# A change to a kernel

A Trainium2 kernel in raw Bass. Each change is traced through the code before it is run; then its result is given, and at the end why.

## The inputs

The reference program's inputs, by name, type and shape:

~~~text
x: float32 [2, 512, 128]
ctx_768: float32 [2, 154, 96]
mask_1x1xSxS2_bk0: bool [1, 1, 512, 154]
L0_xattn_ln_gamma: float32 [128]
L0_xattn_ln_beta: float32 [128]
L0_xattn_Wq: float32 [128, 1024]
L0_xattn_Wkv: float32 [96, 2048]
L0_xattn_Wo: float32 [1024, 128]
L0_xattn_bo: float32 [128]
L0_ffn_gate_w: float32 [8, 128]
L0_ffn_up_w: float32 [8, 128, 128]
L0_ffn_up_b: float32 [8, 128]
L0_ffn_down_w: float32 [8, 128, 128]
L0_ffn_down_b: float32 [8, 128]
L0_ffn_sh_up_w: float32 [128, 128]
L0_ffn_sh_up_b: float32 [128]
L0_ffn_sh_down_w: float32 [128, 128]
L0_ffn_sh_down_b: float32 [128]
L1_xattn_Wq: float32 [128, 512]
L1_xattn_Wk: float32 [96, 512]
L1_xattn_Wv: float32 [96, 512]
L1_xattn_Wo: float32 [512, 128]
L1_xattn_bo: float32 [128]
L1_ffn_Wq: float32 [128, 128]
L1_ffn_Wk: float32 [128, 128]
L1_ffn_Wv: float32 [128, 128]
L1_ffn_Wo: float32 [128, 128]
L1_ffn_g1: float32 [128]
L1_ffn_b1: float32 [128]
L1_ffn_g2: float32 [128]
L1_ffn_b2: float32 [128]
L1_ffn_Wg: float32 [128, 8]
L1_ffn_W1: float32 [8, 128, 64]
L1_ffn_W2: float32 [8, 64, 128]
~~~

## The kernel

This version passes the check below. Parts that the changes do not touch are left out, as marked.

~~~python
import struct
from contextlib import ExitStack
import concourse.bass as bass
from concourse import mybir
F32 = mybir.dt.float32
BF16 = mybir.dt.bfloat16
U32 = mybir.dt.uint32
ALU = mybir.AluOpType
ACT = mybir.ActivationFunctionType
AX = mybir.AxisListType
P = 128
EPS = 1e-5
MINUS_ONES = struct.unpack("<f", bytes([0x80, 0xBF] * 2))[0]
BLOCKED = -float(2.0 ** 100)
def build(nc, t, out):
    B, S, D = t["x"].shape
    _, T, C = t["ctx_768"].shape
    QT = S // P
    R = T - P
    STRIP = 32
    G4 = 4
    DH = 64
    H0 = t["L0_xattn_Wq"].shape[1] // DH
    H1 = t["L1_xattn_Wq"].shape[1] // DH
    E = t["L0_ffn_up_w"].shape[0]
    HS, DS = 16, 8
    XSCALE = float(DH) ** -0.5
    SSCALE = float(DS) ** -0.5
    EH = t["L1_ffn_W1"].shape[2]
    CHUNKS = [(c, min(P, G4 * T - c), list(range(c // T, (min(c + P, G4 * T) - 1) // T + 1)))
              for c in range(0, G4 * T, P)]
    BLOCKS = [(k, h) for k, (_, _, hs) in enumerate(CHUNKS) for h in hs]
    FIRST = [BLOCKS.index((k, hs[0])) for k, (_, _, hs) in enumerate(CHUNKS)]
    assert (B, S, D, DH, QT) == (2, 512, 128, 64, 4) and R <= STRIP and HS * DS == D and 2 * EH == P
    ctx = ExitStack()
    with ctx:
        def sb(name, shape, dt=F32):
            return ctx.enter_context(nc.sbuf_tensor(name, shape, dt))
        def sem(name):
            return ctx.enter_context(nc.semaphore(name))
        class Room:
            def __init__(self, tensor):
                self.tensor, self.used = tensor, 0
            def take(self, n, dt=F32):
                v = self.tensor[:, self.used:self.used + n]
                self.used += n
                return v if dt is F32 else v.bitcast(dt)
        NPT = 16
        PT = sb("PT", [P, NPT, S])
        m = Room(PT[:, 10:NPT, :].rearrange("p c s -> p (c s)"))
        x = sb("x", [P, B, QT, D])
        OT_ = sb("OT", [P, (H0 // 2 + 1) * S])
        xh = sb("xh", [P, B, QT, D])
        xT = sb("xT", [P, B, S])
        ident = sb("ident", [P, P])
        identb = sb("identb", [P, P], BF16)
        rows = sb("rows", [16, P])
        cols = sb("cols", [P, 16])
        bo = sb("bo", [P, 3, D])
        mhalf = sb("mhalf", [P, 16])
        stats = sb("stats", [P, B, QT, 6])
        mv = sb("mv", [P, B, QT, 2])
        ve = sb("ve", [P, B, QT])
        rstd = sb("rstd", [P, B, QT])
        v2 = sb("v2", [P, B, QT])
        r2 = sb("r2", [P, B, QT])
        ctxm = m.take(B * C).rearrange("p (b c) -> p b c", b=B)
        ctxr = m.take(B * C).rearrange("p (b c) -> p b c", b=B)[0:STRIP]
        ctxT = m.take(B * G4 * T).rearrange("p (b r k) -> p b r k", b=B, r=G4)
        masku = m.take(QT * T // 4, mybir.dt.uint8).rearrange("p (q k) -> p q k", q=QT)
        maskb = m.take(QT * T // 2, BF16).rearrange("p (q k) -> p q k", q=QT)
        Wqk = m.take(2 * D).rearrange("p (i d) -> p i d", i=2)
        maskf = OT_[:, 0:QT * T].rearrange("p (q k) -> p q k", q=QT)
        allow = sb("allow", [P, QT, 4])
        own = sb("own", [P, len(BLOCKS)])
        class Layer:
            pass
        xa = []
        for n, H in enumerate((H0, H1)):
            a = Layer()
            a.n, a.H, a.G = n, H, H // G4
            words = H * DH + H // 2 * D + H // 2 * B * T + 2 * 2 * S
            words += B * H // G4 * len(BLOCKS) * DH
            if n == 0:
                self_words = (B + 3 + 2 + B * HS // 4 + B * HS // 4) * S
                words = max(words + 2 * (E + 1) * P, self_words) + B * QT * HS * STRIP
            a.words = words
            a.space = sb(f"space{n}", [P, words])
            m = Room(a.space)
            a.Wk = sb(f"Wk{n}", [P, H * DH])
            a.Wv = sb(f"Wv{n}", [P, H * DH])
            a.Wq = m.take(H * DH)
            a.Wo = m.take(H // 2 * D).rearrange("p (c d) -> p c d", d=D)
            a.KT = m.take(H // 2 * B * T).rearrange("p (c b k) -> p c b k", c=H // 2, b=B)
            a.QT = m.take(2 * 2 * S).rearrange("p (u c s) -> p u c s", u=2, c=2)
            a.VB = m.take(B * a.G * len(BLOCKS) * DH).rearrange("p (b g k d) -> p b g k d", b=B, g=a.G, d=DH)
            if n == 0:
                upw = m.take((E + 1) * P).rearrange("p (e h) -> p e h", h=P)
                dnw = m.take((E + 1) * D).rearrange("p (e d) -> p e d", d=D)
            xa.append(a)
        OT = OT_[:, :].rearrange("p (c s) -> p c s", s=S)
        spare = sb("spare", [P, 2 * QT * G4 * DH])
        PQ_SLOTS = 6
        first_slots = PT[:, 5:10, :].rearrange("p c s -> p (c s)")
        def pq(n, u, q):
            i = (QT * u + q) % PQ_SLOTS
            w = G4 * T
            return first_slots[:, i * w:(i + 1) * w] if i < 4 else spare[:, (i - 4) * w:(i - 3) * w]
        def hidden(n, b):
            if n == b:
                return PT[:, 0:E + 1, :]
            return OT if n == 0 else OT[:, B:, :]
# ... lines 113 to 132 left out
        iota = sb("iota", [P, E])
        iotai = sb("iotai", [P, E], mybir.dt.int32)
        oh = sb("oh", [P, B, QT, 2, E])
        comb = sb("comb", [P, B, QT, E])
# ... lines 137 to 141 left out
        m = Room(xa[0].space)
        y = m.take(B * QT * D).rearrange("p (b q d) -> p b q d", b=B, q=QT)
        qk = [[m.take(S // 2, BF16) for _ in range(3)] for _ in range(2)]
        qkr = m.take(2 * S).rearrange("p (i s) -> p i s", i=2)
        stackq = [m.take(HS // 2 * S // 2, BF16).rearrange("p (c s) -> p c s", s=S) for _ in range(B)]
        stackk = [m.take(HS // 2 * S // 2, BF16).rearrange("p (c s) -> p c s", s=S) for _ in range(B)]
        TERMS = 6 * DS
        wide_v = QT * HS * STRIP
        m.used = xa[0].words - B * wide_v
        VS = [m.take(wide_v) for _ in range(B)]
        VS = [v.rearrange("p (q h d) -> p q h d", q=QT, h=HS) for v in VS]
        m = Room(spare)
        OS = m.take(2 * S).rearrange("p (i s) -> p i s", i=2)
        On = m.take(QT * HS * DS).rearrange("p (q h d) -> p q h d", q=QT, h=HS)
        zs = sb("zs", [P, 2, QT, G4])
        scratch = nc.dram_tensor("parts_scratch", [B, 2, 6, P, S], BF16).ap()
        pS = [ctx.enter_context(nc.psum_tensor(f"pS{i}", [P, 1024], F32)) for i in range(2)]
        pT = [ctx.enter_context(nc.psum_tensor(f"pT{i}", [P, 512], F32)) for i in range(2)]
        pC = [ctx.enter_context(nc.psum_tensor(f"pC{i}", [P, 512], F32)) for i in range(2)]
        BANK = {f"{r}{i}": b[i] for r, b in (("S", pS), ("T", pT), ("C", pC)) for i in range(2)}
        FULL = {n: sem(f"{n}_full") for n in BANK}
        FREE = {n: sem(f"{n}_free") for n in BANK}
        RING = {"S": ("S0", "S1"), "T": ("T0", "T1"), "C": ("C0", "C1"), "W": ("T0", "T1", "C1"), "A": ("C0",)}
        uses = {r: 0 for r in RING}
        turns = {n: 0 for n in BANK}
        at = {}
        W = {k: sem(f"ld_{k}") for k in ("x0", "x1", "ctx", "rows", "mask", "Wq0", "Wk0", "Wv0", "Wo0", "bo", "gate",
                                         "upw", "dnw", "Wq1", "Wk1", "Wv1", "Wo1", "Wg", "Ws", "W1", "W2")}
        ident_ready = sem("ident_ready")
        consts = sem("consts")
        ctx_ready = sem("ctx_ready")
        ctx_pads = sem("ctx_pads")
        wv_pads = sem("wv_pads")
        p_ready = sem("p_ready")
        nm_ready = sem("nm_ready")
        stats_ready = sem("stats_ready")
        rstd_ready = sem("rstd_ready")
        xh_ready = sem("xh_ready")
        xb_ready = sem("xb_ready")
        mask_ready = sem("mask_ready")
        allow_ready = sem("allow_ready")
        mp_ready = sem("mp_ready")
        lg_ready = sem("lg_ready")
        ex_ready = sem("ex_ready")
        rounded = [sem("q_rounded"), sem("k_rounded")]
        thirds = [sem("q_thirds"), sem("k_thirds")]
        cparts_ready = sem("cparts_ready")
        kpads_ready = sem("kpads_ready")
# ... lines 190 to 195 left out
        stored = sem("stored")
        chain = {e: sem(f"{e}_chain") for e in ("dve", "act", "pool")}
        links = dict.fromkeys(chain, 0)
        block = ctx.enter_context(nc.Block())
        units = [[(b, g) for b in range(B) for g in range(H // G4)] for H in (H0, H1, HS)]
        AHEAD = units[1].index((1, H1 // G4 - 1))
        PARKS = (3, 4)
        STACK_LOADS = 4
        def filled(eng, key):
            bank, turn = at[key]
            eng.wait_ge(FULL[bank], turn + 1)
            return BANK[bank]
        def freed(key):
            return FREE[at[key][0]]
        def taken(eng, key):
            eng.wait_ge(freed(key), at[key][1] + 1)
        def link(eng, name, ins):
            links[name] += 1
            ins.then_inc(chain[name], 1)
            eng.wait_ge(chain[name], links[name])
        @block.tensor
        def _(pe):
            mm = nc.tensor.matmul
            tr = nc.tensor.transpose
            def claim(ring, key):
                bank = RING[ring][uses[ring] % len(RING[ring])]
                assert key not in at, key
                at[key] = (bank, turns[bank])
                if turns[bank]:
                    pe.wait_ge(FREE[bank], turns[bank])
                uses[ring] += 1
                turns[bank] += 1
                return BANK[bank]
            def warm(ring, count):
                bank = RING[ring][uses[ring] % len(RING[ring])]
                if turns[bank]:
                    pe.wait_ge(FREE[bank], turns[bank])
                for _ in range(count):
                    mm(BANK[bank][:, 0:S].rearrange("p (q k) -> p q k", q=QT), identb[:, :],
                       identb[:, :].unsqueeze(1).broadcast_to([P, QT, P]), start=True, stop=True)
            def full(key):
                return FULL[at[key][0]]
            def xt(stage, b, ring="C"):
                pe.wait_ge(xh_ready, stage * B + b + 1)
                ps = claim(ring, ("xT", stage, b))
                for q in range(QT):
                    last = tr(ps[:, q * P:(q + 1) * P], xh[:, b, q, :], ident[:, :])
                last.then_inc(full(("xT", stage, b)), 1)
            def context():
                pe.wait_ge(ident_ready, 1)
                pe.wait_ge(W["ctx"], 32)
                ps = claim("T", "ctxT")
                for b in range(B):
                    tr(ps[0:C, b * T:b * T + P], ctxm[:, b, :], ident[:, :])
                    last = tr(ps[0:C, b * T + P:(b + 1) * T], ctxr[0:R, b, :], ident[0:R, 0:R])
                last.then_inc(full("ctxT"), 1)
            def columns():
                pe.wait_ge(W["rows"], 16 * 8)
                ps = claim("C", "cols")
                tr(ps[:, 0:15], rows[0:15, :], ident[0:15, 0:15]).then_inc(full("cols"), 1)
                pe.wait_ge(W["gate"], 16)
                ps = claim("C", "gateT")
                tr(ps[:, 0:E], gwr[:, :], ident[0:E, 0:E]).then_inc(full("gateT"), 1)
            def keysT(a):
                n = a.n
                pe.wait_ge(W[f"Wk{n}"], 16)
                pe.wait_ge(ctx_ready, 1)
                pe.wait_ge(ctx_pads, n + 1)
                for c in range(a.H // 2):
                    ps = claim("C", ("kT", n, c))
                    mm(ps[:, 0:B * T].rearrange("p (b k) -> p b k", b=B), a.Wk[:, c * P:(c + 1) * P],
                       ctxT[:, :, 0, :], start=True, stop=True).then_inc(full(("kT", n, c)), 1)
            def queries(a, u):
                n, uu = a.n, units[a.n]
# ... lines 270 to 276 left out
                for c in range(2):
                    ps = claim("T", ("q", n, u, c))
                    mm(ps[:, :], a.Wq[:, (2 * g + c) * P:(2 * g + c + 1) * P], xT[:, b, :],
                       start=True, stop=True).then_inc(full(("q", n, u, c)), 1)
            def context_values(a, b, ks):
                n = a.n
                if b == 0 and ks[0] == 0:
                    pe.wait_ge(W[f"Wv{n}"], 16)
                    pe.wait_ge(wv_pads, n + 1)
                    taken(pe, "ctxT")
                wv = a.Wv[:, :].rearrange("c (g j d) -> c g j d", j=G4, d=DH)
                for k in ks:
                    c0, size, hs = CHUNKS[k]
                    ps = claim("C", ("v", n, b, k))
                    o = ps[0:size, 0:a.G * len(hs) * DH].rearrange("p (g j d) -> p g j d", g=a.G, d=DH)
                    mm(o, ctxT[:, b, :, :].rearrange("c r k -> c (r k)")[:, c0:c0 + size],
                       wv[:, :, hs[0]:hs[-1] + 1, :], start=True, stop=True).then_inc(full(("v", n, b, k)), 1)
            def scores(a, u, q):
                n, uu = a.n, units[a.n]
                if u == len(uu):
                    return
                b, g = uu[u]
                if q == 0:
                    if n == 0 and u == 0:
                        pe.wait_ge(mask_ready, 1)
                    for i in range(2):
                        taken(pe, ("kT", n, 2 * g + i))
                        taken(pe, ("q", n, u, i))
                ps = claim("S", ("s", n, u, q))
                if n == 0:
                    for e in range(2):
                        mm(ps[:, 512 * e:512 * e + 2 * T].rearrange("p (j k) -> p j k", j=2),
                           identb[:, :], maskb[:, q, :].unsqueeze(1).broadcast_to([P, 2, T]),
                           start=True, stop=False, skip_group_check=True)
                for i in range(2):
                    for e in range(2):
                        r = slice(DH * e, DH * (e + 1))
                        last = mm(ps[:, 512 * e + T * i:512 * e + T * (i + 1)], a.QT[r, u % 2, i, q * P:(q + 1) * P],
                                  a.KT[r, 2 * g + i, b, :], start=(n == 1), stop=True, skip_group_check=True)
                last.then_inc(full(("s", n, u, q)), 1)
            def cross(a, ahead=None):
                n, uu = a.n, units[a.n]
                def turn(u):
                    pe.wait_ge(p_ready, QT * (n * len(units[0]) + u + 1))
                    for k, (c0, size, hs) in enumerate(CHUNKS):
                        ps = claim("TTCTC"[k], ("pt", n, u, k))
                        for q in range(QT):
                            last = tr(ps[0:size, q * P:(q + 1) * P], pq(n, u, q)[:, c0:c0 + size], ident[:, :])
                        last.then_inc(full(("pt", n, u, k)), 1)
                def values(u, c):
                    b, g = uu[u]
                    pair = {2 * c, 2 * c + 1}
# ... lines 329 to 332 left out
                    ps = claim("C", ("o", n, u, c))
                    parts_ = sorted(((k, sorted(pair & set(hs))) for k, (_, _, hs) in enumerate(CHUNKS)
                                     if pair & set(hs)), key=lambda e: -len(e[1]))
                    for i, (k, hs) in enumerate(parts_):
                        size, block = CHUNKS[k][1], BLOCKS.index((k, hs[0]))
                        last = mm(ps[DH * (hs[0] - 2 * c):DH * (hs[-1] - 2 * c + 1), :],
                                  a.VB[0:size, b, g, block:block + len(hs), :].rearrange("p j d -> p (j d)"),
                                  PT[0:size, k, :], start=(i == 0), stop=(i == len(parts_) - 1),
                                  skip_group_check=True)
                    last.then_inc(full(("o", n, u, c)), 1)
                def project(u):
                    b, g = uu[u]
                    pe.wait_ge(W[f"Wo{n}"], 16)
                    taken(pe, ("o", n, u, 1))
                    ps = claim("C", ("proj", n, b))
                    for q in range(QT):
                        for c in range(a.H // 2):
                            last = mm(ps[:, q * D:(q + 1) * D], OT[:, c, q * P:(q + 1) * P], a.Wo[:, c, :],
                                      start=(c == 0), stop=(c == a.H // 2 - 1))
                    last.then_inc(full(("proj", n, b)), 1)
# ... lines 353 to 387 left out
            def gate(n, b, ring="C"):
                taken(pe, ("xT", 1 + 3 * n, b))
                if n == 0:
                    taken(pe, "gateT")
                else:
                    pe.wait_ge(W["Wg"], 16)
                ps = claim(ring, ("gate", n, b))
                for q in range(QT):
                    last = mm(ps[:, q * E:(q + 1) * E], xT[:, b, q * P:(q + 1) * P],
                              gateT[:, :] if n == 0 else Wg[:, :], start=True, stop=True)
                last.then_inc(full(("gate", n, b)), 1)
            def up(n, b, e):
                if e == 0:
                    pe.wait_ge(W["upw"] if n == 0 else W["W1"], 32 if n == 0 else 16)
                if n == 0:
                    ps = claim("T", ("up", n, b, e))
                    last = mm(ps[:, :], upw[:, e, :], xT[:, b, :], start=True, stop=True)
                else:
                    ps = claim("S", ("up", n, b, e))
                    for i in range(2):
                        w = W1[:, 4 * e + 2 * i:4 * e + 2 * i + 2, :].rearrange("p e h -> p (e h)")
                        last = mm(ps[:, S * i:S * (i + 1)], w, xT[:, b, :], start=True, stop=True)
                last.then_inc(full(("up", n, b, e)), 1)
            def weight_rows(n, b, ring="C"):
                pe.wait_ge(cparts_ready, B * n + b + 1)
                ps = claim(ring, ("cT", n, b))
                for q in range(QT):
                    last = tr(ps[0:3 * E, q * 64:(q + 1) * 64].bitcast(BF16),
                              cparts[:, b, q, :, :].rearrange("p a e -> p (a e)"), identb[:, :])
                last.then_inc(full(("cT", n, b)), 1)
                if n == 0:
                    ps = claim("C", ("combT", b))
                    for q in range(QT):
                        last = tr(ps[0:E, q * P:(q + 1) * P], comb[:, b, q, :], ident[:, :])
                    last.then_inc(full(("combT", b)), 1)
# ... lines 423 to 519 left out
            def self_in(b):
# ... lines 521 to 524 left out
                for i in range(2):
                    ps = claim("C", ("qk", b, i))
                    mm(ps[:, :], Wqk[:, i, :], xT[:, b, :],
                       start=True, stop=True).then_inc(full(("qk", b, i)), 1)
                ps = claim("C", ("vs", b))
                for q in range(QT):
# ... lines 531 to 533 left out
            def self_attention():
# ... lines 535 to 550 left out
                def values(u, kt, pv):
                    b, g = uu[u]
                    taken(pe, ("sst", u, kt, G4 - 1))
                    for j in range(G4):
                        last = mm(pv[STRIP * j:STRIP * (j + 1), :], VS[b][:, kt, G4 * g + j, :],
                                  PT[:, (4 * kt + j) % NPT, :], start=(kt == 0), stop=(kt == QT - 1))
                    last.then_inc(full(("spv", u)) if kt == QT - 1 else p_used, 1)
                def maxima(u):
                    pe.wait_ge(mp_ready, u + 1)
                    ps = claim("W", ("smT", u))
                    for q in range(QT):
                        last = tr(ps[0:8, q * 64:(q + 1) * 64].bitcast(BF16),
                                  mparts[:, u % 2, q, :, :].rearrange("p a h -> p (a h)"), identb[:, :])
                    last.then_inc(full(("smT", u)), 1)
                def back(u):
                    taken(pe, ("spv", u))
                    ps = claim("A", ("sO", u))
                    for q in range(QT):
                        last = tr(ps[:, q * P:(q + 1) * P], OS[:, u % 2, q * P:(q + 1) * P], ident[:, :])
                    last.then_inc(full(("sO", u)), 1)
                def row_outT(b):
                    taken(pe, ("sO", b * G + G - 1))
                    ps = claim("W", ("onT", b))
                    for q in range(QT):
                        last = tr(ps[:, q * P:(q + 1) * P], On[:, q, :, :].rearrange("p h d -> p (h d)"), ident[:, :])
                    last.then_inc(full(("onT", b)), 1)
                def row_project(b):
                    taken(pe, ("onT", b))
                    ps = claim("S", ("sproj", b))
                    for q in range(QT):
                        last = mm(ps[:, q * D:(q + 1) * D], OT[:, b, q * P:(q + 1) * P], Ws[:, 3, :],
                                  start=True, stop=True)
                    last.then_inc(full(("sproj", b)), 1)
# ... lines 584 to 594 left out
                for u in range(len(uu)):
# ... lines 596 to 599 left out
                    for kt in range(QT):
                        for j in range(G4):
                            c, r = (G4 * g + j) // 2, slice(64 * (j % 2), 64 * (j % 2) + TERMS + 2)
                            ps = claim("W", ("sst", u, kt, j))
                            mm(ps[:, :], stackk[b][r, c, kt * P:(kt + 1) * P], stackq[b][r, c, :],
                               start=True, stop=True).then_inc(full(("sst", u, kt, j)), 1)
                            if j == 1:
                                score_pair()
# ... lines 608 to 642 left out
        def _(act):
            A = nc.scalar
            cp = A.copy
            def xt(stage, b):
                ps = filled(act, ("xT", stage, b))
                if stage in (0, 3, 4):
                    c = {0: 0, 3: 2, 4: 4}[stage]
                    if (stage, b) == (0, 0):
                        taken(act, "cols")
                    A.activation(xT[:, b, :], ps[:, :], ACT.Identity, bias=cols[:, c + 1:c + 2],
                                 scale=cols[:, c:c + 1]).then_inc(freed(("xT", stage, b)), 1)
                else:
                    cp(xT[:, b, :], ps[:, :]).then_inc(freed(("xT", stage, b)), 1)
            def keysT(a):
                for c in range(0, a.H // 2, 2):
                    ps = filled(act, ("kT", a.n, c))
                    A.activation(a.KT[:, c, :, :].rearrange("p b k -> p (b k)"), ps[:, 0:B * T], ACT.Copy,
                                 scale=XSCALE).then_inc(freed(("kT", a.n, c)), 1)
            def queries(a, u):
                if u >= len(units[a.n]):
                    return
                b, g = units[a.n][u]
                if g == 0:
                    xt(2 * a.n, b)
                    if (a.n, u) == (0, 0):
                        context_values(a, 0, (4,))
                ps = filled(act, ("q", a.n, u, 0))
                cp(a.QT[:, u % 2, 0, :], ps[:, :]).then_inc(freed(("q", a.n, u, 0)), 1)
            def context_values(a, b, ks):
                n = a.n
                for k in ks:
                    c0, size, hs = CHUNKS[k]
                    ps = filled(act, ("v", n, b, k))
                    v = ps[0:size, 0:a.G * len(hs) * DH].rearrange("p (g j d) -> p g j d", g=a.G, d=DH)
                    for j in range(len(hs)):
                        last = A.activation(a.VB[0:size, b, :, FIRST[k] + j, 0:DH], v[:, :, j, :], ACT.Copy,
                                            scale=own[0:size, FIRST[k] + j:FIRST[k] + j + 1])
                    last.then_inc(freed(("v", n, b, k)), 1)
# ... lines 681 to 698 left out
                def copy_chunk(u, k):
                    size = CHUNKS[k][1]
                    ps = filled(act, ("pt", n, u, k))
                    cp(PT[0:size, k, :], ps[0:size, :]).then_inc(freed(("pt", n, u, k)), 1)
                def outputs(u, c):
                    ps = filled(act, ("o", n, u, c))
                    cp(OT[:, 2 * uu[u][1] + c, :], ps[:, :]).then_inc(freed(("o", n, u, c)), 1)
                def exponentials(u, q0, q1):
                    if u == len(uu):
                        return
                    for q in range(q0, q1):
                        ps = filled(act, ("s", n, u, q))
                        act.wait_ge(nm_ready, QT * (n * len(units[0]) + u) + q + 1)
                        for j in range(G4):
                            c = 512 * (j % 2) + T * (j // 2)
                            last = A.activation(pq(n, u, q)[:, j * T:(j + 1) * T], ps[:, c:c + T], ACT.Exp,
                                                bias=nm[:, u % 2, q, j:j + 1],
                                                accum_out=z[:, u % 2, q, j:j + 1])
                        last.then_inc(freed(("s", n, u, q)), 1)
# ... lines 718 to 745 left out
            def gate(n, b):
                act.wait_ge(lg_ready, B * n + b + 1)
                A.activation(ex[:, b, :, :], ex[:, b, :, :], ACT.Exp).then_inc(ex_ready, 1)
            def up(n, b, e):
                ps = filled(act, ("up", n, b, e))
                if n == 0:
                    A.activation(hidden(n, b)[:, e, :], ps[:, :], ACT.Silu, bias=cols[:, 6 + e:7 + e]).then_inc(freed(("up", n, b, e)), 1)
                else:
                    A.activation(hidden(n, b)[:, 2 * e:2 * e + 2, :].rearrange("p e s -> p (e s)"), ps[:, :],
                                 ACT.Relu).then_inc(freed(("up", n, b, e)), 1)
            def weight_rows(n, b):
                ps = filled(act, ("cT", n, b))
                cp(cT[:, b, :], ps[0:3 * E, 0:256].bitcast(BF16)).then_inc(freed(("cT", n, b)), 1)
                if n == 0:
                    ps = filled(act, ("combT", b))
                    cp(combT[:, b, :], ps[0:E, :]).then_inc(freed(("combT", b)), 1)
            def ffn0():
                for b in range(B):
                    xt(1, b)
                    if b == 1:
                        gate(0, 0)
                        gate(0, 1)
                    for e in range(E + 1):
                        up(0, b, e)
                weight_rows(0, 0)
                weight_rows(0, 1)
                queries(xa[1], 0)
            def ffn1_first(u, kt):
                u -= len(units[2]) - 3
                if (u, kt) == (0, 0):
                    xt(4, 0)
                if (u, kt) == (0, 2):
                    up(1, 0, 0)
                if (u, kt) == (0, 3):
                    gate(1, 0)
                    up(1, 0, 1)
                if (u, kt) == (1, 1):
                    weight_rows(1, 0)
            def ffn1_last():
                xt(4, 1)
                gate(1, 1)
                for e in range(2):
                    up(1, 1, e)
                weight_rows(1, 1)
            def self_attention():
                uu, G = units[2], HS // G4
                def maxima(u):
                    ps = filled(act, ("smT", u))
                    if u >= 2:
                        act.wait_ge(mrow_ready, 16 * 4 * (u - 1))
                    cp(mT[:, u % 2, :], ps[0:8, 0:256].bitcast(BF16)).then_inc(freed(("smT", u)), 1)
                def back(u):
                    ps = filled(act, ("spv", u))
                    cp(OS[:, u % 2, :], ps[:, :]).then_inc(freed(("spv", u)), 1)
                def row_outT(b):
                    ps = filled(act, ("onT", b))
                    cp(OT[:, b, :], ps[:, :]).then_inc(freed(("onT", b)), 1)
# ... lines 803 to 826 left out
            act.dma_start(ctxr[0:R, :, :], t["ctx_768"][:, P:T, :].rearrange("b k c -> k b c")).then_inc(W["ctx"], 16)
            act.dma_start(xa[0].Wk[0:C, :], t["L0_xattn_Wkv"][:, 0:H0 * DH]).then_inc(W["Wk0"], 16)
            act.dma_start(xa[0].Wv[0:C, :], t["L0_xattn_Wkv"][:, H0 * DH:2 * H0 * DH]).then_inc(W["Wv0"], 16)
            ps = filled(act, "ctxT")
            rows_ = ps[0:C, 0:B * T].rearrange("c (b k) -> c b k", b=B)
            cp(ctxT[0:C, :, 0, :], rows_).then_inc(ctx_ready, 1)
            cp(ctxT[0:C, :, 1:G4, :], rows_.unsqueeze(2).broadcast_to([C, B, G4 - 1, T])).then_inc(freed("ctxT"), 1)
            keysT(xa[0])
            ps = filled(act, "cols")
# ... lines 836 to 844 left out
        def _(dve):
            V = nc.vector
            tt = V.tensor_tensor
            def seq(ins):
                link(dve, "dve", ins)
            def statistics(stage, b):
                src = y if stage == 4 else x
                if stage == 0:
                    dve.wait_ge(W[f"x{b}"], 16)
                for q in range(QT):
                    ins = V.bn_stats(stats[:, b, q, :], src[:, b, q, :])
                seq(ins)
                for q in range(QT):
                    ins = V.bn_aggr(mv[:, b, q, :], stats[:, b, q, :])
                ins.then_inc(stats_ready, 1)
# ... lines 860 to 872 left out
            def keysT(a, cs):
                for c in cs:
                    ps = filled(dve, ("kT", a.n, c))
                    V.tensor_scalar(a.KT[:, c, :, :].rearrange("p b k -> p (b k)"), ps[:, 0:B * T], XSCALE, None,
                                    ALU.mult).then_inc(freed(("kT", a.n, c)), 1)
            def queries(a, u):
                if u >= len(units[a.n]):
                    return
                ps = filled(dve, ("q", a.n, u, 1))
                V.tensor_copy(a.QT[:, u % 2, 1, :], ps[:, :]).then_inc(freed(("q", a.n, u, 1)), 1)
            def context_values(a, b, ks):
                for k in ks:
                    c0, size, hs = CHUNKS[k]
                    ps = filled(dve, ("v", a.n, b, k))
                    v = ps[0:size, 0:a.G * len(hs) * DH].rearrange("p (g j d) -> p g j d", g=a.G, d=DH)
                    for j in range(len(hs)):
                        ins = V.tensor_scalar(a.VB[0:size, b, :, FIRST[k] + j, 0:DH], v[:, :, j, :],
                                              own[0:size, FIRST[k] + j:FIRST[k] + j + 1], None, ALU.mult)
                    ins.then_inc(freed(("v", a.n, b, k)), 1)
            def self_in(b):
                for k in range(2):
                    for i in range(2):
                        dve.wait_ge(rounded[i], 2 * b + k + 1)
                        if k == 0:
                            src = filled(dve, ("qk", b, i))[:, :]
                            tt(qkr[:, i, :], src, qk[i][0], ALU.subtract).then_inc(freed(("qk", b, i)), 1)
                        else:
                            if b:
                                dve.wait_ge(parked[i], 16 * PARKS[i])
                            tt(qk[i][2], qkr[:, i, :], qk[i][1], ALU.subtract).then_inc(thirds[i], 1)
            def maxima(a, u, q0, q1):
                n, uu = a.n, units[a.n]
                if u == len(uu):
                    return
                for q in range(q0, q1):
                    ps = filled(dve, ("s", n, u, q))
                    V.tensor_reduce(nm[:, u % 2, q, :],
                                    ps[:, :].rearrange("p (e k) -> p e k", e=2)[:, :, 0:2 * T].rearrange(
                                        "p e (i k) -> p i e k", i=2), AX.X, ALU.max, negate=True)\
                        .then_inc(nm_ready, 1)
            def cross(a, ahead=None):
                n, uu = a.n, units[a.n]
                def copy_chunk(u, k):
                    size = CHUNKS[k][1]
                    ps = filled(dve, ("pt", n, u, k))
                    V.tensor_copy(PT[0:size, k, :], ps[0:size, :]).then_inc(freed(("pt", n, u, k)), 1)
                def divide(u, q):
                    if u == len(uu):
                        return
                    taken(dve, ("s", n, u, q))
                    r = rz[:, u % 2, q, :]
                    seq(V.reciprocal(r, z[:, u % 2, q, :]))
                    o = pq(n, u, q).rearrange("p (j k) -> p j k", j=G4)
                    tt(o, o, r.unsqueeze(2).broadcast_to([P, G4, T]), ALU.mult).then_inc(p_ready, 1)
                def project(b):
                    dve.wait_ge(xb_ready, B * 2 * n + b + 1)
                    ps = filled(dve, ("proj", n, b))
                    row = x[:, b, :, :].rearrange("p q d -> p (q d)")
                    tt(row, ps[:, :], row, ALU.add).then_inc(freed(("proj", n, b)), 1)
                    taken(dve, ("proj", n, b))
                    statistics(2 * n + 1, b)
# ... lines 934 to 977 left out
            def logits(n, b):
                l = lg[:, b, :, :]
                ps = filled(dve, ("gate", n, b))
                V.tensor_copy(l.rearrange("p q e -> p (q e)"), ps[:, 0:QT * E]).then_inc(freed(("gate", n, b)), 1)
                taken(dve, ("gate", n, b))
                seq(V.tensor_reduce(g1[:, b, :, 0], l, AX.X, ALU.max))
                tt(ex[:, b, :, :], l, g1[:, b, :, 0:1].broadcast_to([P, QT, E]), ALU.subtract).then_inc(lg_ready, 1)
            def gate(n, b):
                e_, z = ex[:, b, :, :], g1[:, b, :, 1:2]
# ... lines 987 to 1020 left out
            def weights(n, b, e):
                ps = filled(dve, ("cb", n, b, e))
                if e == 0:
                    ups = E + 1 if n == 0 else 2
                    taken(dve, ("up", n, b, ups - 1))
                    taken(dve, ("up", n, b, ups - 2))
                h = hidden(n, b)[:, e, :] if n == 0 else \
                    hidden(n, b)[:, 2 * e:2 * e + 2, :].rearrange("p e s -> p (e s)")
                tt(h, h, ps[:, :], ALU.mult).then_inc(freed(("cb", n, b, e)), 1)
            def downs(n, b):
                dve.wait_ge(xb_ready, B * (1 + 2 * n) + b + 1)
                ps = filled(dve, ("dn", n, b))
                row = x[:, b, :, :].rearrange("p q d -> p (q d)")
                tt(row, row, ps[:, 0:S], ALU.add).then_inc(freed(("dn", n, b)), 1)
            def ffn0():
                logits(0, 0)
# ... lines 1037 to 1054 left out
            def ffn1_first(u, kt):
                u -= len(units[2]) - 3
                if (u, kt) == (0, 1):
                    logits(1, 0)
                if (u, kt) == (0, 3):
                    gate(1, 0)
                if u == 1 and kt >= 2:
                    weights(1, 0, kt - 2)
                if (u, kt) == (2, 3):
                    downs(1, 0)
            def ffn1_last():
                logits(1, 1)
                gate(1, 1)
                for e in range(2):
                    weights(1, 1, e)
                downs(1, 1)
            def self_attention():
                uu, G = units[2], HS // G4
                pairs = iter([(u, k) for u in range(len(uu)) for k in range(8)])
                def maxima(count):
                    for _ in range(count):
                        u, k = next(pairs, (None, None))
                        if u is None:
                            return
                        ps = filled(dve, ("ss", u, k))
                        j = 2 * (k % 2)
                        V.tensor_reduce(mx[:, u % 2, k // 2, j:j + 2], ps[:, :].rearrange("p (i k) -> p i k", i=2),
                                        AX.X, ALU.max).then_inc(freed(("ss", u, k)), 1)
                def back(u):
                    b, g = uu[u]
                    ps = filled(dve, ("sO", u))
                    v = ps[:, :].rearrange("p (q j d) -> p q j d", q=QT, j=G4)
                    z = zs[:, u % 2, :, :]
                    seq(V.reciprocal(z, v[:, :, :, DS]))
                    tt(On[:, :, G4 * g:G4 * (g + 1), :], v[:, :, :, 0:DS],
                       z.unsqueeze(3).broadcast_to([P, QT, G4, DS]), ALU.mult).then_inc(freed(("sO", u)), 1)
                def row_project(b):
                    ps = filled(dve, ("sproj", b))
                    row = y[:, b, :, :].rearrange("p q d -> p (q d)")
                    tt(row, ps[:, 0:S], row, ALU.add).then_inc(freed(("sproj", b)), 1)
                    taken(dve, ("sproj", b))
                    statistics(4, b)
# ... lines 1097 to 1101 left out
                for u in range(len(uu)):
                    b, g = uu[u]
                    for kt in range(QT):
                        maxima(1)
                        if kt == 0 and u:
                            back(u - 1)
                        maxima(1)
                        if u and g == 0 and kt == 2:
                            row_project(b - 1)
                        if u and g == 0 and kt == 3:
                            normalise(4, b - 1)
                        ffn1_first(u, kt)
                back(len(uu) - 1)
                row_project(B - 1)
                normalise(4, B - 1)
            seq(V.memset(ctxT[C:P, :, :, :], 0.0))
            V.memset(xa[0].Wk[C:P, :], 0.0).then_inc(ctx_pads, 1)
            statistics(0, 0)
            dve.wait_ge(W["mask"], 16)
            V.tensor_scalar(maskb[:, :, :], masku[:, :, :], -BLOCKED, BLOCKED, ALU.mult, ALU.add)\
                .then_inc(mask_ready, 1)
            seq(V.tensor_copy(maskf[:, :, :], masku[:, :, :]))
            seq(V.tensor_reduce(allow[:, :, 0], maskf[:, :, :], AX.X, ALU.add))
            seq(V.reciprocal(allow[:, :, 1], allow[:, :, 0]))
            V.tensor_scalar(allow[:, :, 2], allow[:, :, 1], 0.0, None, ALU.mult).then_inc(allow_ready, 1)
            keysT(xa[0], (1, 3))
            normalise(0, 0)
            keysT(xa[0], (5, 7))
            dve.wait_ge(consts, 1)
            context_values(xa[0], 0, (1, 3))
            queries(xa[0], 0)
            statistics(0, 1)
            cross(xa[0])
            ffn0()
            cross(xa[1], ahead=AHEAD)
            self_attention()
            ffn1_last()
        @block.gpsimd
        def _(pool):
            G = nc.gpsimd
            def seq(ins):
                link(pool, "pool", ins)
            for m in (ident, identb):
                seq(G.memset(m[:, :], 0.0))
            seq(G.affine_select(out=identb[:, :], in_=identb[:, :], compare_op=ALU.not_equal, fill=1.0, base=0,
                                pattern=[[-1, P]], channel_multiplier=1))
            G.affine_select(out=ident[:, :], in_=ident[:, :], compare_op=ALU.not_equal, fill=1.0, base=0,
                            pattern=[[-1, P]], channel_multiplier=1).then_inc(ident_ready, 1)
            pool.wait_ge(ident_ready, 1)
            G.memset(xa[0].Wv[C:P, :], 0.0).then_inc(wv_pads, 1)
            pool.wait_ge(wv_pads, 1)
            seq(G.memset(mhalf[:, :], -0.5))
            seq(G.memset(own[:, :], 1.0))
            for i, (k, h) in enumerate(BLOCKS):
                c0 = CHUNKS[k][0]
                for base, sign in ((c0 - T * h, 1), (T * (h + 1) - 1 - c0, -1)):
                    if base >= (0 if sign > 0 else CHUNKS[k][1] - 1):
                        continue
                    seq(G.affine_select(out=own[:, i:i + 1], in_=own[:, i:i + 1], compare_op=ALU.is_ge, fill=0.0,
                                        base=base, pattern=[[0, 1]], channel_multiplier=sign))
            G.memset(v2[:, :, :], 0.0).then_inc(consts, 1)
            pool.wait_ge(consts, 1)
            def norm(stage, b):
                pool.wait_ge(stats_ready, B * stage + b + 1)
                half = mhalf[:, 0:QT]
                twice = stage in (0, 3)
                seq(G.tensor_scalar(ve[:, b, :], mv[:, b, :, 1], EPS, None, ALU.add))
                ins = G.tensor_tensor(rstd[:, b, :], ve[:, b, :], half, ALU.pow)
                if twice:
                    seq(ins)
                    seq(G.tensor_tensor(v2[:, b, :], mv[:, b, :, 1], rstd[:, b, :], ALU.mult))
                    seq(G.tensor_tensor(v2[:, b, :], v2[:, b, :], rstd[:, b, :], ALU.mult))
                    seq(G.tensor_scalar(v2[:, b, :], v2[:, b, :], EPS, None, ALU.add))
                    ins = G.tensor_tensor(r2[:, b, :], v2[:, b, :], half, ALU.pow)
                    if stage == 0:
                        seq(ins)
                        ins = G.tensor_tensor(r2[:, b, :], r2[:, b, :], rstd[:, b, :], ALU.mult)
                ins.then_inc(rstd_ready, 1)
            def add_bias(stage, b):
                pool.wait_ge(xh_ready, B * stage + b + 1)
                if stage == 0 and b == 0:
                    pool.wait_ge(W["bo"], 48)
                o = x[:, b, :, :]
                if stage == 0:
                    pool.wait_ge(allow_ready, 1)
                    seq(G.tensor_tensor(o, o, allow[:, :, 2].unsqueeze(2).broadcast_to([P, QT, D]), ALU.add))
                G.tensor_tensor(o, o, bo[:, stage, :].unsqueeze(1).broadcast_to([P, QT, D]), ALU.add)\
                    .then_inc(xb_ready, 1)
            def expert_selections():
                for c in (H0 // 2 - 2, H0 // 2 - 1):
                    taken(pool, ("kT", 0, c))
                seq(G.memset(selc[:, :, :], 0.0))
                for part in range(3):
                    seq(G.affine_select(out=selc[:, :, :], in_=selc[:, :, :], compare_op=ALU.not_equal, fill=1.0,
                                        base=-E * part, pattern=[[-1, E], [0, P]], channel_multiplier=1))
                seq(G.iota(iotai[:, :], pattern=[[1, E]], base=0, channel_multiplier=0))
                G.tensor_copy(iota[:, :], iotai[:, :]).then_inc(consts, 1)
                pool.wait_ge(consts, 2)
            norm(0, 0)
            norm(0, 1)
            pool.wait_ge(rstd_ready, B)
            for b in range(B):
                seq(G.memset(VS[b][:, :, :, DS:STRIP], 0.0))
                G.memset(VS[b][:, :, :, DS:DS + 1], 1.0).then_inc(vpads_ready, 1)
                pool.wait_ge(vpads_ready, b + 1)
            G.memset(xa[1].Wk[C:P, :], 0.0).then_inc(ctx_pads, 1)
            G.memset(xa[1].Wv[C:P, :], 0.0).then_inc(wv_pads, 1)
            pool.wait_ge(ctx_pads, 2)
            pool.wait_ge(wv_pads, 2)
            add_bias(0, 0)
            add_bias(0, 1)
            pool.wait_ge(xb_ready, B)
            expert_selections()
            pool.wait_ge(W["Ws"], 64)
            for i in range(2):
                G.tensor_copy(Wqk[:, i, :].rearrange("p (d par c) -> p c par d", d=DS, par=2),
                              Ws[:, i, :].rearrange("p (c par d) -> p c par d", par=2, d=DS)).then_inc(wqk_ready, 1)
                pool.wait_ge(wqk_ready, i + 1)
            for stage in (1, 2):
                for b in range(B):
                    norm(stage, b)
                    add_bias(stage, b)
            pool.wait_ge(xb_ready, 3 * B)
            for b in range(B):
                r = slice(32, 64)
                seq(G.memset(stackk[b][r, :, :].bitcast(F32), MINUS_ONES))
                r = slice(96, 128)
                G.memset(stackk[b][r, :, :].bitcast(F32), MINUS_ONES).then_inc(kpads_ready, 1)
                pool.wait_ge(kpads_ready, b + 1)
            def parts(u):
                taken(pool, ("ss", u, 7))
                m, r = mx[:, u % 2, :, :], mr[:, u % 2, :, :]
                hi, lo = (mparts[:, u % 2, :, a, :] for a in range(2))
                seq(G.tensor_copy(hi, m))
                seq(G.tensor_tensor(r, m, hi, ALU.subtract))
                G.tensor_copy(lo, r).then_inc(mp_ready, 1)
            norm(3, 0)
            norm(3, 1)
            pool.wait_ge(rstd_ready, 4 * B)
            per = len(units[2]) // B
            for b in range(B):
                for u in range(b * per + 2 * b, min((b + 1) * per + 2, B * per)):
                    parts(u)
                norm(4, b)
                pool.wait_ge(xh_ready, B * 4 + b + 1)
                G.tensor_tensor(x[:, b, :, :], x[:, b, :, :], y[:, b, :, :], ALU.add).then_inc(xb_ready, 1)
        @block.sync
        def _(sp):
            def load(dst, src, name):
                sp.dma_start(dst, src).then_inc(W[name], 16)
            def row(v):
                return v.rearrange("(a d) -> a d", a=1)
            load(x[:, 0, :, :], t["x"][0].rearrange("(q p) d -> p q d", p=P), "x0")
            load(masku[:, :, :], t["mask_1x1xSxS2_bk0"][0, 0].rearrange("(q p) k -> p q k", p=P), "mask")
            for i, k in enumerate(("L0_xattn_ln_gamma", "L0_xattn_ln_beta", "L1_ffn_g1", "L1_ffn_b1",
                                   "L1_ffn_g2", "L1_ffn_b2")):
                load(rows[i:i + 1, :], row(t[k]), "rows")
            load(rows[6:14, :], t["L0_ffn_up_b"], "rows")
            load(rows[14:15, :], row(t["L0_ffn_sh_up_b"]), "rows")
            load(gwr[:, :], t["L0_ffn_gate_w"], "gate")
            load(xa[0].Wq[:, :], t["L0_xattn_Wq"], "Wq0")
            load(x[:, 1, :, :], t["x"][1].rearrange("(q p) d -> p q d", p=P), "x1")
            for i, k in enumerate(("L0_xattn_bo", "L0_ffn_sh_down_b", "L1_xattn_bo")):
                load(bo[:, i, :], t[k].partition_broadcast(P), "bo")
            load(xa[0].Wo[:, :, :], t["L0_xattn_Wo"].rearrange("(c p) d -> p c d", p=P), "Wo0")
            load(xa[1].Wq[:, :], t["L1_xattn_Wq"], "Wq1")
            load(xa[1].Wk[0:C, :], t["L1_xattn_Wk"], "Wk1")
            load(xa[1].Wv[0:C, :], t["L1_xattn_Wv"], "Wv1")
            load(upw[:, 0:E, :], t["L0_ffn_up_w"].rearrange("e d h -> d e h"), "upw")
            load(upw[:, E, :], t["L0_ffn_sh_up_w"], "upw")
            load(dnw[:, 0:E, :], t["L0_ffn_down_w"].rearrange("e h d -> h e d"), "dnw")
            load(dnw[:, E, :], t["L0_ffn_sh_down_w"], "dnw")
            load(dnb[:, :], t["L0_ffn_down_b"], "dnw")
            load(xa[1].Wo[:, :, :], t["L1_xattn_Wo"].rearrange("(c p) d -> p c d", p=P), "Wo1")
            for i, k in enumerate(("Wq", "Wk", "Wv", "Wo")):
                load(Ws[:, i, :], t[f"L1_ffn_{k}"], "Ws")
            load(Wg[:, :], t["L1_ffn_Wg"], "Wg")
            load(W1[:, :, :], t["L1_ffn_W1"].rearrange("e d h -> d e h"), "W1")
            load(W2[:, :, :], t["L1_ffn_W2"].rearrange("(c i) h d -> (i h) c d", i=2), "W2")
            def fill_stacks(b):
                for i in range(2):
                    copies = (((0, slice(0, 3)), (1, slice(3, 5)), (2, slice(5, 6))),
                              ((0, slice(0, 4, 3)), (0, slice(5, 6)), (1, slice(1, 5, 3)), (2, slice(2, 3))))[i]
                    for j, to in copies:
                        sp.wait_ge(rounded[i] if j < 2 else thirds[i], (2 * b + j if j < 2 else b) + 1)
                        dst = scratch[b, i, to].rearrange("r p s -> p r s")
                        src = qk[i][j].unsqueeze(1).broadcast_to([P, dst.shape[1], S])
                        sp.dma_start(dst, src).then_inc(parked[i], 16)
                for i in range(2):
# ... lines 1291 to 1298 left out
            def fill_maxima(u):
                b, g = units[2][u]
                taken(sp, ("smT", u))
                for part in range(2):
                    for pair in range(2):
                        m0 = G4 * part + 2 * pair
                        sp.dma_start(stackq[b][48 + part:P:64, 2 * g + pair, :], mT[m0:m0 + 2, u % 2, :])\
                            .then_inc(mrow_ready, 16)
# ... lines 1307 to 1315 left out
_INS = ["x", "ctx_768", "mask_1x1xSxS2_bk0", "L0_xattn_ln_gamma", "L0_xattn_ln_beta", "L0_xattn_Wq",
# ... lines 1317 to 1321 left out
def kernel(**inputs):
# ... lines 1323 to 1328 left out
    for name in _INS:
        a = _np.ascontiguousarray(inputs[name])
        arrays[f"in_{name}_dram"] = a
        aps[name] = nc.dram_tensor(f"in_{name}_dram", a.shape, _mybir.dt.from_np(a.dtype),
                                   kind="ExternalInput").ap()
    shape = inputs["x"].shape
    out = nc.dram_tensor("out_0_dram", shape, _mybir.dt.float32, kind="ExternalOutput").ap()
# ... lines 1336 to 1339 left out
~~~

## The check

Each version is built for the chip and then run in the instruction-level simulator with its race detector on. The run must end, and the outputs must be finite and agree with the reference within bounds. A version can fail by a data race, a semaphore race, a deadlock, NaN or inf, wrong values, a read of memory that it has not written, or a refusal by the build. The simulator fills memory that was never written with NaN and refuses most reads of bytes that still belong to an earlier tile.

## Change 1, to the kernel above

~~~diff
--- before.py
+++ after.py
@@ -304,10 +304,11 @@
                         taken(pe, ("q", n, u, i))
                 ps = claim("S", ("s", n, u, q))
                 if n == 0:
-                    for e in range(2):
+                    for e, half in ((0, 0), (1, 1), (0, 1), (1, 0)):
+                        r = slice(DH * half, DH * (half + 1))
                         mm(ps[:, 512 * e:512 * e + 2 * T].rearrange("p (j k) -> p j k", j=2),
-                           identb[:, :], maskb[:, q, :].unsqueeze(1).broadcast_to([P, 2, T]),
-                           start=True, stop=False, skip_group_check=True)
+                           identb[r, :], maskb[r, q, :].unsqueeze(1).broadcast_to([DH, 2, T]),
+                           start=(e == half), stop=False, skip_group_check=True)
                 for i in range(2):
                     for e in range(2):
                         r = slice(DH * e, DH * (e + 1))
~~~

### Trace

1. The diff has one hunk, in the TensorE `scores`, branch `n == 0`.
- The loop `for e in range(2)` becomes four trips `(e, half)` = (0,0), (1,1), (0,1), (1,0), with `r = slice(DH * half, DH * (half + 1))`.
- The operands become `identb[r, :]` (64 × 128 bf16) and `maskb[r, q, :]` broadcast to `[DH, 2, T]`.
- `start=True` becomes `start=(e == half)`.
- It touches the S-ring tensors `pS0`/`pS1` (`[P, 1024]` fp32, two banks each; call columns 0-511 bank A and 512-1023 bank B). No semaphore, allocation or claim changes.

2. Are the operands legal? Both SBUF operands start at the same partition, 0 for half 0 and 64 for half 1, with K = 64. The Trainium skill, "TensorE: Matmul & The Clock Gate", says the row tile position follows the operands' start partition, at 0/32/64/96. Both starts are allowed. The output still has 128 partitions from partition 0 and 2T columns inside one bank. Nothing printed gives grounds for a refusal.

3. Who writes the bytes read? `identb` is finished by the `seq(G.affine_select(out=identb...` link before `ident_ready`, which PE meets in `context()`. `maskb` is written whole by `V.tensor_scalar(maskb[:, :, :], ...).then_inc(mask_ready, 1)`, and `pe.wait_ge(mask_ready, 1)` precedes the first trip at u = 0, q = 0. The new reads are sub-ranges of fully written tensors, so no unwritten byte is touched.

4. The arithmetic: `out[m, k] = sum over p in r of identb[p, m] * maskb[p, q, k]`. For half 0 this is the mask row for m < 64 and 0 for m ≥ 64. Half 1 gives the reverse. The two halves add up to the full mask.

5. The flags, by bank:
- Trip 1, (0,0): bank A, rows 0-63, start=True. It clears A's bits on all four quadrants and writes the top mask with zeros below.
- Trip 2, (1,1): bank B, rows 64-127, start=True. It writes zeros on top and the bottom mask.
- Trip 3, (0,1): bank A, rows 64-127, start=False. The bits are set, so it adds the bottom mask.
- Trip 4, (1,0): bank B, rows 0-63, start=False. It adds the top mask.
Each bank gets exactly one start, on its first write. Executed one after another, the values equal the old ones, and `BLOCKED + 0` is exact.

6. The row tiles, by bank. The score matmuls that follow use `r = slice(DH * e, DH * (e + 1))` with `start=(n == 1)`, false here, in the order (i,e) = (0,0), (0,1), (1,0), (1,1). There, bank A always pairs with rows 0-63 and bank B with rows 64-127. The full sequence in one claim is now:
- A/rows 0, B/rows 64, A/rows 64, B/rows 0 (mask)
- A/rows 0, B/rows 64, A/rows 0, B/rows 64 (scores)
In the passing code, the mask writes used the full 128-row array, and each bank then saw only one 64-row tile. Now bank A gets rows 0, then 64, then 0. Bank B gets rows 64, then 0, then 64.

7. Does queue order separate trips 1 and 3? Matmuls start and end in program order, but those in distinct row groups overlap in time, starting a few nanoseconds apart, as the page cited in step 2 states. Trips 1 and 2 can run together. Trip 3 shares its row group with trip 2, not with trip 1, and nothing ties it to trip 1's completion. The Trainium skill, "PSUM — Partial Sum Buffer", says different row tiles must not reach one bank at the same time, and software must synchronise them. It records a collision error, or silently wrong sums, for two such writes into one bank × quadrant. Trips 1 and 3 write the same columns 0 to 2T on all 128 partitions.

8. Is there a closing line? The four mask matmuls carry no `then_inc`, and no `pe.wait_ge` stands between them. The only increment is `last.then_inc(full(("s", n, u, q)), 1)` on the eighth matmul. `claim` waits on `FREE[bank]` only before trip 1. Trip 4 then score (0,1) in bank B, and trip 3 then score (0,0) in bank A, repeat the same unsynchronised pairing.

9. The other trips: u = 0, q = 0 takes S0 at turn 0, q = 1 takes S1, and every later layer-0 unit repeats the pattern. Layer 1 skips the branch. The inner `r` is rebound before the score loop uses it. FULL and FREE counts are unchanged, so no wait shifts. The caller in `cross` is partly left out and is not assumed.

10. Weighing: shapes, initialisation, accumulation flags and semaphore counts all hold. The remaining fault is two row tiles writing one PSUM bank with nothing ordering them, present from the first `scores` call on every schedule. The interleaving of the other tile between the pair may let the detector accept it, which leaves some room for a pass. The forecast is a PSUM bank conflict reported as a data race.

Verdict before the run: it fails with a data race (chance of passing: 33 in 100).

### Result

The version failed with a data race.

~~~text
PsumBankConflict: PSUM bank conflict (core 0): PE WRITE(pS0) and the earlier PE WRITE(pS0) both use PSUM bank 0, partitions 0-31, and nothing orders them: the earlier instruction is PE instruction #27 and engine PE is only synchronized with PE instructions through #25. PSUM collision: two Tensor Engine matmuls from different row tiles (stationary operands at SBUF partitions 0 and 64, tiling mode 64x128) write the same PSUM bank quadrant (partitions 0-127 and 0-127) without ordering. The PE array runs different row tiles of one tiling mode concurrently; on trn2 this is NRT error 1004 (PSUM_COLLISION) at 4 or more fp32 columns per matmul and silently wrong sums at 1-2 columns.
Prior Instruction I-112 :  PE Matmult wait:S[T0_free]>=2 out=[dt.float32@pS0_set:[[1024, 128], [1, 308]]] in=[dt.bfloat16@PT_set+13780:[[16384, 64], [0, 2], [1, 154]], dt.bfloat16@identb_set:[[128, 64], [1, 128]]] start_tensor_calc=True stop_tensor_calc=False tile_size=(64, 128) tile_position=(0, 0) 
Current Instruction I-114 :  PE Matmult out=[dt.float32@pS0_set:[[1024, 128], [1, 308]]] in=[dt.bfloat16@PT_set+1062356:[[16384, 64], [0, 2], [1, 154]], dt.bfloat16@identb_set+8192:[[128, 64], [1, 128]]] start_tensor_calc=False stop_tensor_calc=False tile_size=(64, 128) tile_position=(64, 0) 
~~~

## Trying a fix

Steps 6 to 8 found this: I-112 is trip (0,0), PE #27, row tile 0; I-114 is trip (0,1), row tile 64, both in bank 0 of pS0. PE is synchronized only through #25. A completion wait and same-tile adjacency with the scores must order every pair.

~~~diff
--- before.py
+++ after.py
@@ -195,5 +195,5 @@
         p_used = sem("p_used")
         stored = sem("stored")
-        chain = {e: sem(f"{e}_chain") for e in ("dve", "act", "pool")}
+        chain = {e: sem(f"{e}_chain") for e in ("dve", "act", "pool", "pe")}
         links = dict.fromkeys(chain, 0)
         block = ctx.enter_context(nc.Block())
@@ -305,9 +305,11 @@
                 ps = claim("S", ("s", n, u, q))
                 if n == 0:
-                    for e, half in ((0, 0), (1, 1), (0, 1), (1, 0)):
+                    for e, half in ((0, 1), (1, 0), (0, 0), (1, 1)):
                         r = slice(DH * half, DH * (half + 1))
-                        mm(ps[:, 512 * e:512 * e + 2 * T].rearrange("p (j k) -> p j k", j=2),
-                           identb[r, :], maskb[r, q, :].unsqueeze(1).broadcast_to([DH, 2, T]),
-                           start=(e == half), stop=False, skip_group_check=True)
+                        last = mm(ps[:, 512 * e:512 * e + 2 * T].rearrange("p (j k) -> p j k", j=2),
+                                  identb[r, :], maskb[r, q, :].unsqueeze(1).broadcast_to([DH, 2, T]),
+                                  start=(e != half), stop=False, skip_group_check=True)
+                        if (e, half) == (1, 0):
+                            link(pe, "pe", last)
                 for i in range(2):
                     for e in range(2):
~~~

The crossed tiles now go first and start each bank. The link on (1,0) waits until both are complete, since matmuls complete in order. Then (0,0) and (1,1) use the same row tile per bank as the scores, so no second wait is needed. Each bank still has one start and the same sum. The new semaphore grows by one per call and depends only on PE. The risk is a left-out line that iterates over chain, or a detector that does not credit (0,1). Chance of passing: 90 in 100.

The patched version passed the check.

The run confirms that one completion wait plus the new trip order satisfies the detector and keeps the outputs within bounds; the patched version was not run on a chip. It cures the fault: the crossed halves finish before the matching ones start, and the 64-row split stays. Given up is any overlap between the two rounds, once per layer-0 `scores` call. The wait and the reordering were not tested apart. The printed lines show no other place to mend.

## Why change 1 failed

The deciding rule comes from the Trainium skill, "PSUM — Partial Sum Buffer": two row tiles must not write one bank at the same time, and software has to keep them apart. Before the change the mask writes used all 128 rows and the scores tied `r` to `e`, so each bank saw a single 64-row tile. A chip can meet this fault: for two such writes that collide, that page and the message both give error 1004 at 4 or more fp32 columns, and these matmuls write 2T.

The trace in hindsight. Steps 6 to 8 decided it, and they hold. The result settles the doubt in step 10: the other bank's matmul between the pair does not order it. The further pairings in step 8, trip 3 then score (0,0) and trip 4 then score (0,1), were not reported, since the run stopped first. In the patched version the last mask write of each bank uses the same row tile as its scores, so queue order is enough there. Step 9 took the first claim to be u = 0, q = 0 on S0 with the caller left out; the message naming `pS0` agrees.

To carry over. When matmuls use only part of the array's rows, list for each PSUM bank and quadrant which row tiles write it. Where two row tiles of one tiling mode write the same bank and quadrant, the later write must wait for the earlier one to complete, for example on a semaphore that the earlier matmul increments; within one tiling mode, queue order is enough only between writes from the same row tile.
